# A change to a kernel

A Trainium2 kernel in raw Bass. Each change is traced through the code before it is run; then its result is given, and at the end why.

## The inputs

From the reference program:

~~~python
kernel_name = 'mk_cond_seq_d1_seqx_r4_557c2a'
_drawn_inputs = setup_inputs
def setup_inputs(seed: int=0):
    np.random.seed(seed)
    _w = jnp.asarray
    def _rec_inputs():
        import jax
        import jax.numpy as jnp
        _rk = jax.random.key(seed)
        x = -1.528e-05 + 0.9999 * jax.random.normal(jax.random.fold_in(_rk, 1), (64, 64, 512), jnp.float32)
        _lenS = 64 - jax.random.randint(jax.random.fold_in(_rk, 7), (64,), 0, max(1, 64 // 4) + 1, jnp.int32)
        _lenS2 = 64 - jax.random.randint(jax.random.fold_in(_rk, 8), (64,), 0, max(1, 64 // 4) + 1, jnp.int32)
        itok_B_1_2 = jax.random.randint(jax.random.fold_in(_rk, 11), (64,), 1, 3, jnp.int32)
        return (x, itok_B_1_2)
    x, itok_B_1_2 = _rec_inputs()
    def _L0_cond_setup():
        import jax, jax.numpy as jnp
        import numpy as np
        B, S, H = (8, 512, 512)
        BN = 256
        E = 3
        LN_EPS = 1e-05
        key = jax.random.key(seed)
        ks = jax.random.split(key, 8)
        stream = jax.random.randint(ks[0], (B,), 0, E, dtype=jnp.int32)
        hidden_states = jax.random.normal(ks[1], (B, S, H), dtype=jnp.float32)
        W_down = jax.random.normal(ks[2], (E, H, BN), dtype=jnp.float32) * 0.02
        b_down = jnp.zeros((E, BN), dtype=jnp.float32)
        W_up = jax.random.normal(ks[3], (E, BN, H), dtype=jnp.float32) * 0.02
        b_up = jnp.zeros((E, H), dtype=jnp.float32)
        ln_w = jnp.ones((E, H), dtype=jnp.float32)
        ln_b = jnp.zeros((E, H), dtype=jnp.float32)
        return {'stream': stream, 'hidden_states': hidden_states, 'W_down': W_down, 'b_down': b_down, 'W_up': W_up, 'b_up': b_up, 'ln_w': ln_w, 'ln_b': ln_b}
    _L0_cond_all = _L0_cond_setup()
    _L0_cond_in = {k: v for k, v in _L0_cond_all.items() if k in ('W_down', 'b_down', 'W_up', 'b_up', 'ln_w', 'ln_b')}
    del _L0_cond_all
    return {'x': x, 'itok_B_1_2': itok_B_1_2, 'L0_cond_W_down': _L0_cond_in['W_down'], 'L0_cond_b_down': _L0_cond_in['b_down'], 'L0_cond_W_up': _L0_cond_in['W_up'], 'L0_cond_b_up': _L0_cond_in['b_up'], 'L0_cond_ln_w': _L0_cond_in['ln_w'], 'L0_cond_ln_b': _L0_cond_in['ln_b']}
def setup_inputs(seed=0):
    import zlib
    import numpy as np
    out = dict(_drawn_inputs(seed))
    spreads = {'L0_cond_b_down': (0.0, 0.413),
     'L0_cond_b_up': (0.0, 0.1),
     'L0_cond_ln_w': (1.0, 0.2),
     'L0_cond_ln_b': (0.0, 0.1)}
    factors = {}
    for name, (base, spread) in spreads.items():
        noise = np.random.default_rng([zlib.crc32(name.encode()), seed]).standard_normal(out[name].shape)
        drawn = base * np.exp(spread * noise) if base else spread * noise
        out[name] = jnp.asarray(drawn.astype(out[name].dtype))
    for name, factor in factors.items():
        out[name] = (out[name] * factor).astype(out[name].dtype)
    return out
~~~

## The kernel

This version passes the check below.

~~~python
from contextlib import ExitStack
import concourse.bass as bass
from concourse import mybir
F32 = mybir.dt.float32
F32R = mybir.dt.float32r
I32 = mybir.dt.int32
ALU = mybir.AluOpType
ACT = mybir.ActivationFunctionType
P = 128
LN_EPS = 1e-5
def adapter_program(nc, x, itok, w_down, b_down, w_up, b_up, ln_w, ln_b, out):
    B, S, H = x.shape
    E, _, BN = w_down.shape
    assert 2 * S == P and H % P == 0 and BN % P == 0 and B & (B - 1) == 0
    assert E == 3
    KH = H // P
    KB = BN // P
    TILES = (B + E - 1) // 2
    SLOTS = 2 * TILES
    RANGE = 1 << (E * B - 1).bit_length()
    assert RANGE * SLOTS < 2 ** 24
    TO_EVEN = 1.5 * 2 ** 24
    FAR = 8
    DEEP = 4
    PAR = 2
    UNROLL = FAR
    STORE_A_LAG = FAR + 6
    STORE_B_LAG = 5
    WARM_UPS_BEFORE, WARM_UPS_AFTER = 11, 3
    with ExitStack() as ctx:
        def sb(name, shape, dt=F32):
            return ctx.enter_context(nc.sbuf_tensor(name, shape, dt))
        def ps(name, shape, dt=F32):
            return ctx.enter_context(nc.psum_tensor(name, shape, dt))
        def sem(name):
            return ctx.enter_context(nc.semaphore(name))
        ident = sb("ident", [P, P])
        half_neg = sb("half_neg", [P, 1])
        gelu_junk = sb("gelu_junk", [P, 1])
        before = sb("before", [B, B])
        slot_row = sb("slot_row", [B, SLOTS])
        batch_col = sb("batch_col", [B, 1])
        wd = sb("wd", [P, E, KH, BN])
        wd_hi = sb("wd_hi", [P, E * KH * BN], F32R)
        wd_lo = sb("wd_lo", [P, E * KH * BN], F32R)
        wu = sb("wu", [P, E, KB, H])
        wu_hi = sb("wu_hi", [P, E * KB * H], F32R)
        wu_lo = sb("wu_lo", [P, E * KB * H], F32R)
        bd_rows = sb("bd_rows", [P, E * BN])
        bu_rows = sb("bu_rows", [P, E * H])
        lnw_rows = sb("lnw_rows", [P, E * H])
        lnb_rows = sb("lnb_rows", [P, E * H])
        itok_all_i = sb("itok_all_i", [B, B], I32)
        itok_all = sb("itok_all", [B, B])
        itok_own = sb("itok_own", [B, 1])
        own_only = sb("own_only", [B, B])
        same_before = sb("same_before", [B, B])
        rank = sb("rank", [B, 1])
        of_expert = sb("of_expert", [B, E - 1, B])
        count = sb("count", [B, E - 1])
        even_count = sb("even_count", [B, E - 1])
        behind = sb("behind", [B, E - 1])
        slots_before = sb("slots_before", [B, E - 1])
        ahead = sb("ahead", [B, 1])
        pos = sb("pos", [B, 1])
        code = sb("code", [B, 1])
        key_col = sb("key_col", [B, 1])
        onehot = sb("onehot", [B, SLOTS])
        zero_row = sb("zero_row", [1, SLOTS])
        key_filled = sb("key_filled", [1, 1 + SLOTS], I32)
        key_f = sb("key_f", [1, 1 + SLOTS])
        slot_batch = sb("slot_batch", [1, SLOTS], I32)
        slot_batch_f = sb("slot_batch_f", [1, SLOTS])
        slot_same = sb("slot_same", [1, SLOTS])
        slot_store = sb("slot_store", [1, SLOTS], I32)
        io_table = sb("io_table", [1, 3 * (TILES + STORE_A_LAG)], I32)
        tile_expert = sb("tile_expert", [1, TILES], I32)
        x_sb = sb("x_sb", [P, FAR, H])
        xb = sb("xb", [P, DEEP, H])
        xT_hi = sb("xT_hi", [P, PAR, KH * P], F32R)
        xT_lo = sb("xT_lo", [P, PAR, KH * P], F32R)
        hb = sb("hb", [P, PAR, BN])
        g = sb("g", [P, PAR, BN])
        gT_hi = sb("gT_hi", [P, PAR, KB * P], F32R)
        gT_lo = sb("gT_lo", [P, PAR, KB * P], F32R)
        r = sb("r", [P, DEEP, H])
        r_sum = sb("r_sum", [P, DEEP])
        r_nmean = sb("r_nmean", [P, DEEP])
        sq_junk = sb("sq_junk", [P, H])
        sq_sum = sb("sq_sum", [P, DEEP])
        var_eps = sb("var_eps", [P, DEEP])
        rstd = sb("rstd", [P, DEEP])
        centred = sb("centred", [P, PAR, H])
        scaled = sb("scaled", [P, DEEP, H])
        res = sb("res", [P, FAR, H])
        xT_ps = [ps(f"xT_ps{i}", [P, KH * P]) for i in range(PAR)]
        h_ps = [ps(f"h_ps{i}", [P, 512]) for i in range(PAR)]
        gT_ps = [ps(f"gT_ps{i}", [P, 512]) for i in range(PAR)]
        y_ps = [ps(f"y_ps{i}", [P, H]) for i in range(PAR)]
        key_ps = gT_ps[1]
        itok_in = sem("itok_in")
        wd_in = [sem(f"wd_in{e}") for e in range(E)]
        wu_in = [sem(f"wu_in{e}") for e in range(E)]
        bd_in = sem("bd_in")
        bu_in = sem("bu_in")
        lnw_in = sem("lnw_in")
        lnb_in = sem("lnb_in")
        const_raw = sem("const_raw")
        const_ready = sem("const_ready")
        sorting = sem("sorting")
        key_ready = sem("key_ready")
        slots_ready = sem("slots_ready")
        w_hi_ready = sem("w_hi_ready")
        wd_lo_ready = sem("wd_lo_ready")
        wu_lo_ready = sem("wu_lo_ready")
        x_in = [sem(f"x_in{i}") for i in range(FAR)]
        xT_ready = sem("xT_ready")
        xhi_ready = sem("xhi_ready")
        xlo_ready = sem("xlo_ready")
        h_ready = sem("h_ready")
        hb_ready = sem("hb_ready")
        g_ready = sem("g_ready")
        gT_ready = sem("gT_ready")
        ghi_ready = sem("ghi_ready")
        glo_ready = sem("glo_ready")
        y_ready = sem("y_ready")
        xb_ready = sem("xb_ready")
        r_ready = sem("r_ready")
        nmean_ready = sem("nmean_ready")
        sq_ready = sem("sq_ready")
        var_ready = sem("var_ready")
        rstd_ready = sem("rstd_ready")
        centred_ready = sem("centred_ready")
        scaled_ready = sem("scaled_ready")
        last_scaled = sem("last_scaled")
        res_ready = sem("res_ready")
        stored = [sem(f"stored{i}") for i in range(FAR)]
        def ds(start, n):
            return bass.ds(start, n)
        def expert_of(eng, t):
            return nc.values_load(tile_expert[0:1, ds(t, 1)], engines=[eng.engine], min_val=0, max_val=E - 1,
                                  skip_runtime_bounds_check_because="the sort clamps the experts")
        def landed_count(t, c):
            return 32 * (t // FAR + 1) if isinstance(t, int) else t * (32 // FAR) + 32 - (32 // FAR) * (c % FAR)
        def tiles(eng, step, first, last):
            whole = (last + 1 - first) // UNROLL
            with eng.Fori(0, whole) as k:
                for c in range(UNROLL):
                    step(k * UNROLL + (first + c), (first + c) % UNROLL)
            for t in range(first + whole * UNROLL, last + 1):
                step(t, t % UNROLL)
        def from_tile(t, n):
            return not isinstance(t, int) or t >= n
        def exists(t):
            return not isinstance(t, int) or 0 <= t < TILES
        def rows_of(vector, rows):
            flat = vector if len(vector.shape) == 1 else vector.rearrange("e n -> (e n)")
            return flat.rearrange("(a n) -> a n", a=1).broadcast_to([rows, flat.shape[0]])
        def load_w_down(eng, e):
            eng.dma_start(wd[:, e, :, :], w_down[e].rearrange("(c p) n -> p c n", p=P)).then_inc(wd_in[e], 16)
        def load_w_up(eng, e):
            eng.dma_start(wu[:, e, :, :], w_up[e].rearrange("(c p) n -> p c n", p=P)).then_inc(wu_in[e], 16)
        def w_down_low(eng, e):
            part = slice(e * KH * BN, (e + 1) * KH * BN)
            return eng.tensor_tensor(wd_lo[:, part], wd[:, e, :, :].rearrange("p c n -> p (c n)"),
                                     wd_hi[:, part].bitcast(F32), ALU.subtract)
        def w_up_low(eng, e):
            part = slice(e * KB * H, (e + 1) * KB * H)
            return eng.tensor_tensor(wu_lo[:, part], wu[:, e, :, :].rearrange("p c n -> p (c n)"),
                                     wu_hi[:, part].bitcast(F32), ALU.subtract)
        block = ctx.enter_context(nc.Block())
        @block.sync
        def _(sp):
            sp.dma_start(itok_all_i[:], rows_of(itok, B)).then_inc(itok_in, 16)
            load_w_down(sp, 1)
            load_w_up(sp, 0)
            sp.wait_ge(slots_ready, 2)
            io_regs = [sp.alloc_register(f"io{i}") for i in range(3)]
            def entries(t, first, n):
                sp.reg_load(io_regs[:n], io_table[0:1, ds(3 * t + first, n)])
                return [sp.snap(reg, min_val=0, max_val=B - 1) for reg in io_regs[:n]]
            def load(t, c, batches):
                if from_tile(t, FAR):
                    sp.wait_ge(xT_ready, t - FAR + 1)
                    sp.wait_ge(xb_ready, t - FAR + 1)
                for half in range(2):
                    batch = x[ds(batches[half], 1), :, :].rearrange("a s h -> (a s) h")
                    sp.dma_start(x_sb[half * S:(half + 1) * S, c % FAR, :], batch).then_inc(x_in[c % FAR], 16)
            def store(t, c, batch):
                sp.wait_ge(res_ready, t + 1)
                sp.dma_start(out[ds(batch, 1), :, :].rearrange("a s h -> (a s) h"), res[0:S, c % FAR, :],
                             bounds_check="skip_entire_dma").then_inc(stored[c % FAR], 16)
            load(0, 0, entries(0, 0, 2))
            load_w_up(sp, 1)
            load(1, 1, entries(1, 0, 2))
            sp.dma_start(bd_rows[:], rows_of(b_down, P)).then_inc(bd_in, 16)
            load_w_up(sp, 2)
            load(2, 2, entries(2, 0, 2))
            sp.dma_start(bu_rows[:], rows_of(b_up, P)).then_inc(bu_in, 16)
            load(3, 3, entries(3, 0, 2))
            load(4, 4, entries(4, 0, 2))
            sp.dma_start(lnw_rows[:], rows_of(ln_w, P)).then_inc(lnw_in, 16)
            load(5, 5, entries(5, 0, 2))
            load(6, 6, entries(6, 0, 2))
            sp.dma_start(lnb_rows[:], rows_of(ln_b, P)).then_inc(lnb_in, 16)
            for t in range(7, STORE_A_LAG):
                load(t, t, entries(t, 0, 2))
            sp.wait_ge(slots_ready, 3)
            def body(t, c):
                batch_a, batch_b, out_a = entries(t, 0, 3)
                load(t, c, (batch_a, batch_b))
                store(t - STORE_A_LAG, c - STORE_A_LAG, out_a)
            tiles(sp, body, STORE_A_LAG, TILES - 1)
            for t in range(TILES - STORE_A_LAG, TILES):
                store(t, t, *entries(t + STORE_A_LAG, 2, 1))
            for i in range(FAR):
                sp.wait_ge(stored[i], 32 * len(range(i, TILES, FAR)))
        @block.gpsimd
        def _(pool):
            pool.memset(ident[:], 0.0).then_inc(const_raw, 1)
            pool.memset(before[:], 0.0).then_inc(const_raw, 1)
            pool.memset(half_neg[:], -0.5).then_inc(const_ready, 1)
            pool.iota(slot_row[:], pattern=[[1, SLOTS]], base=0, channel_multiplier=0,
                      allow_small_or_imprecise_dtypes=True).then_inc(const_ready, 1)
            pool.iota(batch_col[:], pattern=[[0, 1]], base=0, channel_multiplier=1,
                      allow_small_or_imprecise_dtypes=True).then_inc(const_ready, 1)
            pool.wait_ge(const_raw, 2)
            pool.affine_select(out=before[:], in_=before[:], compare_op=ALU.is_ge, fill=1.0, base=0,
                               pattern=[[1, B]], channel_multiplier=-1).then_inc(const_ready, 1)
            pool.affine_select(out=ident[:], in_=ident[:], compare_op=ALU.not_equal, fill=1.0, base=0,
                               pattern=[[-1, P]], channel_multiplier=1).then_inc(const_ready, 1)
            for e in range(E - 1):
                pool.wait_ge(w_hi_ready, e + 1)
                w_down_low(pool, e).then_inc(wd_lo_ready, 1)
            pool.wait_ge(w_hi_ready, E + 2)
            w_up_low(pool, 1).then_inc(wu_lo_ready, 1)
            pool.wait_ge(slots_ready, 2)
            def add_bias(t, c):
                e = expert_of(pool, t)
                pool.wait_ge(x_in[c % FAR], landed_count(t, c))
                if from_tile(t, DEEP):
                    pool.wait_ge(r_ready, t - DEEP + 1)
                pool.tensor_tensor(xb[:, c % DEEP, :], x_sb[:, c % FAR, :], bu_rows[:, ds(e * H, H)],
                                   ALU.add).then_inc(xb_ready, 1)
            def power(t, c):
                pool.wait_ge(var_ready, t + 1)
                pool.tensor_tensor(rstd[:, c % DEEP:c % DEEP + 1], var_eps[:, c % DEEP:c % DEEP + 1], half_neg[:],
                                   ALU.pow).then_inc(rstd_ready, 1)
            def scale(t, c):
                e = expert_of(pool, t)
                pool.wait_ge(centred_ready, t + 1)
                if from_tile(t, DEEP):
                    pool.wait_ge(res_ready, t - DEEP + 1)
                pool.tensor_tensor(scaled[:, c % DEEP, :], centred[:, c % PAR, :], lnw_rows[:, ds(e * H, H)],
                                   ALU.mult).then_inc(scaled_ready, 1)
            pool.wait_ge(bu_in, 16)
            for t in range(DEEP):
                add_bias(t, t)
            pool.wait_ge(lnw_in, 16)
            def body(t, c):
                scale(t, c)
                power(t, c)
                add_bias(t + DEEP, c + DEEP)
            for t in range(DEEP + 1):
                body(t, t)
            tiles(pool, body, DEEP + 1, TILES - 1 - DEEP)
            for t in range(TILES - DEEP, TILES):
                if t < TILES - 2:
                    scale(t, t)
                power(t, t)
        @block.scalar
        def _(act):
            load_w_down(act, 0)
            load_w_down(act, 2)
            act.wait_ge(const_ready, 1)
            act.activation(gelu_junk[:], half_neg[:], ACT.Gelu)
            def store(t, c):
                batch = nc.values_load(slot_store[0:1, ds(2 * t + 1, 1)], engines=[act.engine], min_val=0,
                                       max_val=B - 1, skip_runtime_bounds_check_because="the DMA checks it: beyond B - 1 it skips")
                act.wait_ge(res_ready, t + 1)
                act.dma_start(out[ds(batch, 1), :, :].rearrange("a s h -> (a s) h"), res[S:P, c % FAR, :],
                              bounds_check="skip_entire_dma").then_inc(stored[c % FAR], 16)
            def x_hi(t, c):
                act.wait_ge(xT_ready, t + 1)
                act.copy(xT_hi[:, c % PAR, :], xT_ps[c % PAR][:]).then_inc(xhi_ready, 1)
            def gelu(t, c):
                act.wait_ge(hb_ready, t + 1)
                act.activation(g[:, c % PAR, :], hb[:, c % PAR, :], ACT.Gelu).then_inc(g_ready, 1)
            def g_hi(t, c):
                act.wait_ge(gT_ready, t + 1)
                act.copy(gT_hi[:, c % PAR, :], gT_ps[c % PAR][:, 0:BN]).then_inc(ghi_ready, 1)
            def square(t, c):
                act.wait_ge(nmean_ready, t + 1)
                if from_tile(t, 1):
                    act.wait_ge(sq_ready, t)
                act.activation(sq_junk[:], r[:, c % DEEP, :], ACT.Square, bias=r_nmean[:, c % DEEP:c % DEEP + 1],
                               accum_out=sq_sum[:, c % DEEP:c % DEEP + 1]).then_inc(sq_ready, 1)
            def centre(t, c):
                act.wait_ge(nmean_ready, t + 1)
                if from_tile(t, PAR):
                    act.wait_ge(scaled_ready, t - PAR + 1)
                act.activation(centred[:, c % PAR, :], r[:, c % DEEP, :], ACT.Identity,
                               bias=r_nmean[:, c % DEEP:c % DEEP + 1]).then_inc(centred_ready, 1)
            for e in range(E):
                act.wait_ge(wd_in[e], 16)
                act.copy(wd_hi[:, e * KH * BN:(e + 1) * KH * BN],
                         wd[:, e, :, :].rearrange("p c n -> p (c n)")).then_inc(w_hi_ready, 1)
            def wu_high(e):
                act.wait_ge(wu_in[e], 16)
                act.copy(wu_hi[:, e * KB * H:(e + 1) * KB * H],
                         wu[:, e, :, :].rearrange("p c n -> p (c n)")).then_inc(w_hi_ready, 1)
            wu_high(0)
            x_hi(0, 0)
            wu_high(1)
            x_hi(1, 1)
            gelu(0, 0)
            wu_high(2)
            g_hi(0, 0)
            x_hi(2, 2)
            def body(t, c):
                if from_tile(t, 2):
                    g_hi(t - 1, c - 1)
                if from_tile(t, STORE_B_LAG):
                    store(t - STORE_B_LAG, c - STORE_B_LAG)
                if from_tile(t, 2):
                    square(t - 2, c - 2)
                gelu(t, c)
                x_hi(t + 2, c + 2)
                if from_tile(t, 2):
                    centre(t - 2, c - 2)
            act.wait_ge(slots_ready, 3)
            for t in range(1, STORE_B_LAG + 2):
                body(t, t)
            tiles(act, body, STORE_B_LAG + 2, TILES - 3)
            last = TILES - 1
            g_hi(last - 2, last - 2)
            store(last - 6, last - 6)
            square(last - 3, last - 3)
            gelu(last - 1, last - 1)
            centre(last - 3, last - 3)
            g_hi(last - 1, last - 1)
            store(last - 5, last - 5)
            square(last - 2, last - 2)
            gelu(last, last)
            centre(last - 2, last - 2)
            g_hi(last, last)
            store(last - 4, last - 4)
            square(last - 1, last - 1)
            store(last - 3, last - 3)
            square(last, last)
            for t in range(last - 2, TILES):
                store(t, t)
        @block.vector
        def _(dve):
            steps = [0]
            def link(ins):
                steps[0] += 1
                ins.then_inc(sorting, 1)
                dve.wait_ge(sorting, steps[0])
            dve.memset(key_filled[0:1, 0:1], -1)
            dve.memset(zero_row[:], 0.0)
            dve.wait_ge(const_ready, 5)
            dve.wait_ge(itok_in, 16)
            link(dve.tensor_scalar(itok_all[:], itok_all_i[:], 0.0, float(E - 1), ALU.max, ALU.min))
            link(dve.scalar_tensor_tensor(out=own_only[:], in0=itok_all[:], scalar=1.0, in1=ident[0:B, 0:B],
                                          op0=ALU.mult, op1=ALU.mult, accum_out=itok_own[:]))
            dve.scalar_tensor_tensor(out=same_before[:], in0=itok_all[:], scalar=itok_own[:], in1=before[:],
                                     op0=ALU.is_equal, op1=ALU.mult, accum_out=rank[:])
            for e in range(E - 1):
                dve.tensor_scalar(behind[:, e:e + 1], itok_own[:], float(e + 1), None, ALU.is_ge)
            for e in range(E - 1):
                last = dve.tensor_scalar(of_expert[:, e, :], itok_all[:], float(e), None, ALU.is_equal, ALU.add,
                                         accum_out=count[:, e:e + 1])
            link(last)
            link(dve.tensor_scalar(even_count[:], count[:], 0.5, TO_EVEN, ALU.add, ALU.add))
            dve.tensor_scalar(code[:], itok_own[:], float(B), batch_col[:], ALU.mult, ALU.add)
            link(dve.scalar_tensor_tensor(out=slots_before[:], in0=even_count[:], scalar=-TO_EVEN, in1=behind[:],
                                          op0=ALU.add, op1=ALU.mult, accum_out=ahead[:]))
            link(dve.tensor_tensor(pos[:], rank[:], ahead[:], ALU.add))
            dve.tensor_scalar(key_col[:], pos[:], float(RANGE), code[:], ALU.mult, ALU.add)
            dve.tensor_scalar(onehot[:], slot_row[:], pos[:], None, ALU.is_equal).then_inc(key_ready, 1)
            dve.wait_ge(key_ready, 2)
            link(dve.tensor_tensor_scan(key_filled[:, 1:1 + SLOTS], key_ps[0:1, 0:SLOTS], zero_row[:], 0.0,
                                        ALU.max, ALU.max))
            io_view = io_table[:].rearrange("p (t n) -> p t n", n=3)
            dve.tensor_scalar(io_view[:, 0:TILES, 0:2], key_filled[:, 1:1 + SLOTS].rearrange("p (t n) -> p t n", n=2),
                              B - 1, None, ALU.bitwise_and).then_inc(slots_ready, 1)
            dve.tensor_scalar(tile_expert[:], key_filled[:, 1:1 + SLOTS:2], B.bit_length() - 1, RANGE // B - 1,
                              ALU.logical_shift_right, ALU.bitwise_and).then_inc(slots_ready, 1)
            dve.tensor_copy(key_f[:], key_filled[:])
            link(dve.tensor_scalar(slot_batch[:], key_filled[:, 1:1 + SLOTS], B - 1, None, ALU.bitwise_and))
            link(dve.tensor_copy(slot_batch_f[:], slot_batch[:]))
            link(dve.tensor_tensor(slot_same[:], key_f[:, 1:1 + SLOTS], key_f[:, 0:SLOTS], ALU.is_equal))
            link(dve.scalar_tensor_tensor(out=slot_store[:], in0=slot_same[:], scalar=float(B), in1=slot_batch_f[:],
                                     op0=ALU.mult, op1=ALU.add))
            dve.tensor_copy(io_view[:, STORE_A_LAG:, 2], slot_store[:, 0:SLOTS:2]).then_inc(slots_ready, 1)
            dve.wait_ge(w_hi_ready, E)
            w_down_low(dve, E - 1).then_inc(wd_lo_ready, 1)
            def x_lo(t, c):
                dve.wait_ge(xhi_ready, t + 1)
                dve.tensor_tensor(xT_lo[:, c % PAR, :], xT_ps[c % PAR][:], xT_hi[:, c % PAR, :].bitcast(F32),
                                  ALU.subtract).then_inc(xlo_ready, 1)
            def down_bias(t, c):
                e = expert_of(dve, t)
                dve.wait_ge(h_ready, t + 1)
                dve.tensor_tensor(hb[:, c % PAR, :], h_ps[c % PAR][:, 0:BN], bd_rows[:, ds(e * BN, BN)],
                                  ALU.add).then_inc(hb_ready, 1)
            def g_lo(t, c):
                dve.wait_ge(ghi_ready, t + 1)
                dve.tensor_tensor(gT_lo[:, c % PAR, :], gT_ps[c % PAR][:, 0:BN], gT_hi[:, c % PAR, :].bitcast(F32),
                                  ALU.subtract).then_inc(glo_ready, 1)
            def residual(t, c):
                dve.wait_ge(y_ready, t + 1)
                dve.wait_ge(xb_ready, t + 1)
                dve.scalar_tensor_tensor(out=r[:, c % DEEP, :], in0=y_ps[c % PAR][:], scalar=1.0,
                                         in1=xb[:, c % DEEP, :], op0=ALU.mult, op1=ALU.add,
                                         accum_out=r_sum[:, c % DEEP:c % DEEP + 1]).then_inc(r_ready, 1)
            def minus_mean(t, c):
                dve.wait_ge(r_ready, t + 1)
                dve.tensor_scalar(r_nmean[:, c % DEEP:c % DEEP + 1], r_sum[:, c % DEEP:c % DEEP + 1], -1.0 / H, None,
                                  ALU.mult).then_inc(nmean_ready, 1)
            def variance(t, c):
                dve.wait_ge(sq_ready, t + 1)
                dve.tensor_scalar(var_eps[:, c % DEEP:c % DEEP + 1], sq_sum[:, c % DEEP:c % DEEP + 1], 1.0 / H, LN_EPS,
                                  ALU.mult, ALU.add).then_inc(var_ready, 1)
            def scale_last(t):
                e = expert_of(dve, t)
                dve.wait_ge(nmean_ready, t + 1)
                dve.wait_ge(res_ready, t - DEEP + 1)
                dve.scalar_tensor_tensor(out=scaled[:, t % DEEP, :], in0=r[:, t % DEEP, :],
                                         scalar=r_nmean[:, t % DEEP:t % DEEP + 1], in1=lnw_rows[:, ds(e * H, H)],
                                         op0=ALU.add, op1=ALU.mult).then_inc(last_scaled, 1)
            def shift(t, c):
                if isinstance(t, int) and t == 0:
                    dve.wait_ge(lnb_in, 16)
                e = expert_of(dve, t)
                if isinstance(t, int) and t >= TILES - 2:
                    dve.wait_ge(last_scaled, t - (TILES - 2) + 1)
                else:
                    dve.wait_ge(scaled_ready, t + 1)
                dve.wait_ge(rstd_ready, t + 1)
                if from_tile(t, FAR):
                    dve.wait_ge(stored[c % FAR], landed_count(t - FAR, c))
                dve.scalar_tensor_tensor(out=res[:, c % FAR, :], in0=scaled[:, c % DEEP, :],
                                         scalar=rstd[:, c % DEEP:c % DEEP + 1], in1=lnb_rows[:, ds(e * H, H)],
                                         op0=ALU.mult, op1=ALU.add).then_inc(res_ready, 1)
            def wu_low(e):
                dve.wait_ge(w_hi_ready, E + e + 1)
                w_up_low(dve, e).then_inc(wu_lo_ready, 1)
            x_lo(0, 0)
            wu_low(0)
            dve.wait_ge(bd_in, 16)
            down_bias(0, 0)
            x_lo(1, 1)
            wu_low(2)
            g_lo(0, 0)
            down_bias(1, 1)
            x_lo(2, 2)
            def body(t, c):
                if exists(t - 1):
                    residual(t - 1, c - 1)
                if exists(t - 2):
                    variance(t - 2, c - 2)
                if exists(t):
                    g_lo(t, c)
                if exists(t - 1):
                    minus_mean(t - 1, c - 1)
                if exists(t + 1):
                    down_bias(t + 1, c + 1)
                if exists(t + 2):
                    x_lo(t + 2, c + 2)
                if exists(t - 3):
                    shift(t - 3, c - 3)
            for t in range(1, 11):
                body(t, t % UNROLL)
            tiles(dve, body, 11, TILES - 3)
            body(TILES - 2, TILES - 2)
            last = TILES - 1
            shift(last - 3, last - 3)
            residual(last - 1, last - 1)
            variance(last - 2, last - 2)
            g_lo(last, last)
            minus_mean(last - 1, last - 1)
            scale_last(last - 1)
            shift(last - 2, last - 2)
            variance(last - 1, last - 1)
            residual(last, last)
            minus_mean(last, last)
            shift(last - 1, last - 1)
            scale_last(last)
            variance(last, last)
            shift(last, last)
        @block.tensor
        def _(pe):
            pe.wait_ge(key_ready, 1)
            pe.matmul(key_ps[0:1, 0:SLOTS], key_col[:], onehot[:], start=True, stop=True).then_inc(key_ready, 1)
            def warm_up(times):
                for _ in range(times):
                    pe.matmul(h_ps[1][:, 0:P], ident[:], ident[:], start=True, stop=True)
            warm_up(WARM_UPS_BEFORE)
            expert_regs = [pe.alloc_register(f"expert{i}") for i in range(2)]
            def experts_from(t):
                pe.reg_load(expert_regs, tile_expert[0:1, ds(t, 2)])
                return [pe.snap(reg, min_val=0, max_val=E - 1) for reg in expert_regs]
            def transpose_x(t, c):
                pe.wait_ge(x_in[c % FAR], landed_count(t, c))
                for k in range(KH):
                    chunk = slice(k * P, (k + 1) * P)
                    mm = pe.transpose(xT_ps[c % PAR][:, chunk], x_sb[:, c % FAR, chunk], ident[:])
                mm.then_inc(xT_ready, 1)
            def down(t, c, e):
                w0 = e * (KH * BN)
                pe.wait_ge(xhi_ready, t + 1)
                h = h_ps[c % PAR][:, 0:BN]
                for x_half, w_half in ((xT_hi, wd_hi), (xT_hi, wd_lo), (xT_lo, wd_hi)):
                    if x_half is xT_lo:
                        pe.wait_ge(xlo_ready, t + 1)
                    for k in range(KH):
                        mm = pe.matmul(h, x_half[:, c % PAR, k * P:(k + 1) * P], w_half[:, ds(w0 + k * BN, BN)],
                                       start=(w_half is wd_hi and x_half is xT_hi and k == 0),
                                       stop=(x_half is xT_lo and k == KH - 1))
                mm.then_inc(h_ready, 1)
            def transpose_g(t, c):
                pe.wait_ge(g_ready, t + 1)
                for k in range(KB):
                    mm = pe.transpose(gT_ps[c % PAR][:, k * P:(k + 1) * P], g[:, c % PAR, k * P:(k + 1) * P], ident[:])
                mm.then_inc(gT_ready, 1)
            def up(t, c, e):
                w0 = e * (KB * H)
                if from_tile(t, PAR):
                    pe.wait_ge(r_ready, t - PAR + 1)
                pe.wait_ge(ghi_ready, t + 1)
                if isinstance(t, int) and t == 0:
                    pe.wait_ge(w_hi_ready, 2 * E)
                for n, (g_half, w_half) in enumerate(((gT_hi, wu_hi), (gT_hi, wu_lo), (gT_lo, wu_hi))):
                    if isinstance(t, int) and t == 0 and n == 1:
                        pe.wait_ge(wu_lo_ready, E)
                    if g_half is gT_lo:
                        pe.wait_ge(glo_ready, t + 1)
                    for k in range(KB):
                        mm = pe.matmul(y_ps[c % PAR][:], g_half[:, c % PAR, k * P:(k + 1) * P],
                                       w_half[:, ds(w0 + k * H, H)], start=(n == 0 and k == 0),
                                       stop=(n == 2 and k == KB - 1))
                mm.then_inc(y_ready, 1)
            pe.wait_ge(slots_ready, 2)
            transpose_x(0, 0)
            warm_up(WARM_UPS_AFTER)
            pe.wait_ge(wd_lo_ready, E)
            down(0, 0, expert_of(pe, 0))
            transpose_x(1, 1)
            e0, e1 = experts_from(0)
            transpose_g(0, 0)
            down(1, 1, e1)
            transpose_x(2, 2)
            up(0, 0, e0)
            transpose_x(3, 3)
            def body(t, c):
                e_up, e_down = experts_from(t)
                transpose_g(t, c)
                down(t + 1, c + 1, e_down)
                if exists(t + 3):
                    transpose_x(t + 3, c + 3)
                up(t, c, e_up)
            body(1, 1)
            tiles(pe, body, 2, TILES - 4)
            body(TILES - 3, TILES - 3)
            body(TILES - 2, TILES - 2)
            e_up = expert_of(pe, TILES - 1)
            transpose_g(TILES - 1, TILES - 1)
            up(TILES - 1, TILES - 1, e_up)
_INS = ['x', 'itok_B_1_2', 'L0_cond_W_down', 'L0_cond_b_down', 'L0_cond_W_up', 'L0_cond_b_up', 'L0_cond_ln_w',
        'L0_cond_ln_b']
def kernel(**inputs):
    import numpy as _np
    import concourse.bacc as _bacc
    from concourse import mybir as _mybir
    from concourse.bass_utils import run_bass_kernel_spmd as _run
    nc = _bacc.Bacc("TRN2", target_bir_lowering=False, num_devices=1)
    arrays, args = {}, []
    for name in _INS:
        a = _np.ascontiguousarray(inputs[name])
        arrays[f"in_{name}_dram"] = a
        args.append(nc.dram_tensor(f"in_{name}_dram", a.shape, _mybir.dt.from_np(a.dtype), kind="ExternalInput").ap())
    shape = inputs['x'].shape
    args.append(nc.dram_tensor("out_dram", shape, _mybir.dt.float32, kind="ExternalOutput").ap())
    adapter_program(nc, *args)
    r = _run(nc, [arrays], core_ids=[0])
    return r.results[0]["out_dram"]
~~~

## The check

Each version is built for the chip and then run in the instruction-level simulator with its race detector on. The run must end, and the outputs must be finite and agree with the reference within bounds. A version can fail by a data race, a semaphore race, a deadlock, NaN or inf, wrong values, a read of memory that it has not written, or a refusal by the build. The simulator fills memory that was never written with NaN and refuses most reads of bytes that still belong to an earlier tile.

## Change 1, to the kernel above

~~~diff
--- before.py
+++ after.py
@@ -175,6 +175,7 @@
             load_w_down(sp, 1)
             load_w_up(sp, 0)
             sp.wait_ge(slots_ready, 2)
+            last_regs = [sp.alloc_register(f"last{i}") for i in range(5)]
             io_regs = [sp.alloc_register(f"io{i}") for i in range(3)]
             def entries(t, first, n):
                 sp.reg_load(io_regs[:n], io_table[0:1, ds(3 * t + first, n)])
@@ -211,8 +212,11 @@
                 load(t, c, (batch_a, batch_b))
                 store(t - STORE_A_LAG, c - STORE_A_LAG, out_a)
             tiles(sp, body, STORE_A_LAG, TILES - 1)
-            for t in range(TILES - STORE_A_LAG, TILES):
+            sp.reg_load(last_regs, slot_store[0:1, SLOTS - 6:SLOTS - 1])
+            for t in range(TILES - STORE_A_LAG, TILES - 3):
                 store(t, t, *entries(t + STORE_A_LAG, 2, 1))
+            for i in range(3):
+                store(TILES - 3 + i, TILES - 3 + i, sp.snap(last_regs[2 * i], min_val=0, max_val=B - 1))
             for i in range(FAR):
                 sp.wait_ge(stored[i], 32 * len(range(i, TILES, FAR)))
         @block.gpsimd
@@ -274,9 +278,13 @@
             load_w_down(act, 2)
             act.wait_ge(const_ready, 1)
             act.activation(gelu_junk[:], half_neg[:], ACT.Gelu)
-            def store(t, c):
-                batch = nc.values_load(slot_store[0:1, ds(2 * t + 1, 1)], engines=[act.engine], min_val=0,
-                                       max_val=B - 1, skip_runtime_bounds_check_because="the DMA checks it: beyond B - 1 it skips")
+            def place(t):
+                return nc.values_load(slot_store[0:1, ds(2 * t + 1, 1)], engines=[act.engine], min_val=0,
+                                      max_val=B - 1,
+                                      skip_runtime_bounds_check_because="the DMA skips what is beyond B - 1")
+            def store(t, c, batch=None):
+                if batch is None:
+                    batch = place(t)
                 act.wait_ge(res_ready, t + 1)
                 act.dma_start(out[ds(batch, 1), :, :].rearrange("a s h -> (a s) h"), res[S:P, c % FAR, :],
                               bounds_check="skip_entire_dma").then_inc(stored[c % FAR], 16)
@@ -329,27 +337,28 @@
                 if from_tile(t, 2):
                     centre(t - 2, c - 2)
             act.wait_ge(slots_ready, 3)
+            last_places = [place(t) for t in range(TILES - 3, TILES)]
             for t in range(1, STORE_B_LAG + 2):
                 body(t, t)
             tiles(act, body, STORE_B_LAG + 2, TILES - 3)
             last = TILES - 1
             g_hi(last - 2, last - 2)
-            store(last - 6, last - 6)
             square(last - 3, last - 3)
             gelu(last - 1, last - 1)
             centre(last - 3, last - 3)
             g_hi(last - 1, last - 1)
-            store(last - 5, last - 5)
+            store(last - 6, last - 6)
+            centre(last - 2, last - 2)
             square(last - 2, last - 2)
             gelu(last, last)
-            centre(last - 2, last - 2)
+            store(last - 5, last - 5)
             g_hi(last, last)
             store(last - 4, last - 4)
             square(last - 1, last - 1)
             store(last - 3, last - 3)
             square(last, last)
-            for t in range(last - 2, TILES):
-                store(t, t)
+            for t, batch in zip(range(TILES - 3, TILES), last_places):
+                store(t, t, batch)
         @block.vector
         def _(dve):
             steps = [0]
@@ -394,6 +403,8 @@
             link(dve.scalar_tensor_tensor(out=slot_store[:], in0=slot_same[:], scalar=float(B), in1=slot_batch_f[:],
                                      op0=ALU.mult, op1=ALU.add))
             dve.tensor_copy(io_view[:, STORE_A_LAG:, 2], slot_store[:, 0:SLOTS:2]).then_inc(slots_ready, 1)
+            dve.wait_ge(slots_ready, 3)
+            e_last = [expert_of(dve, TILES - 1 - i) for i in range(3)]
             dve.wait_ge(w_hi_ready, E)
             w_down_low(dve, E - 1).then_inc(wd_lo_ready, 1)
             def x_lo(t, c):
@@ -423,17 +434,17 @@
                 dve.wait_ge(sq_ready, t + 1)
                 dve.tensor_scalar(var_eps[:, c % DEEP:c % DEEP + 1], sq_sum[:, c % DEEP:c % DEEP + 1], 1.0 / H, LN_EPS,
                                   ALU.mult, ALU.add).then_inc(var_ready, 1)
-            def scale_last(t):
-                e = expert_of(dve, t)
+            def scale_last(t, e):
                 dve.wait_ge(nmean_ready, t + 1)
                 dve.wait_ge(res_ready, t - DEEP + 1)
                 dve.scalar_tensor_tensor(out=scaled[:, t % DEEP, :], in0=r[:, t % DEEP, :],
                                          scalar=r_nmean[:, t % DEEP:t % DEEP + 1], in1=lnw_rows[:, ds(e * H, H)],
                                          op0=ALU.add, op1=ALU.mult).then_inc(last_scaled, 1)
-            def shift(t, c):
+            def shift(t, c, e=None):
                 if isinstance(t, int) and t == 0:
                     dve.wait_ge(lnb_in, 16)
-                e = expert_of(dve, t)
+                if e is None:
+                    e = expert_of(dve, t)
                 if isinstance(t, int) and t >= TILES - 2:
                     dve.wait_ge(last_scaled, t - (TILES - 2) + 1)
                 else:
@@ -476,20 +487,20 @@
             tiles(dve, body, 11, TILES - 3)
             body(TILES - 2, TILES - 2)
             last = TILES - 1
-            shift(last - 3, last - 3)
             residual(last - 1, last - 1)
             variance(last - 2, last - 2)
+            shift(last - 3, last - 3)
+            minus_mean(last - 1, last - 1)
             g_lo(last, last)
-            minus_mean(last - 1, last - 1)
-            scale_last(last - 1)
-            shift(last - 2, last - 2)
+            scale_last(last - 1, e_last[1])
+            shift(last - 2, last - 2, e_last[2])
             variance(last - 1, last - 1)
             residual(last, last)
             minus_mean(last, last)
-            shift(last - 1, last - 1)
-            scale_last(last)
+            shift(last - 1, last - 1, e_last[1])
             variance(last, last)
-            shift(last, last)
+            scale_last(last, e_last[0])
+            shift(last, last, e_last[0])
         @block.tensor
         def _(pe):
             pe.wait_ge(key_ready, 1)
~~~

### Trace

1. Diff in order.
 - SP: five registers `last_regs`; one `reg_load` of `slot_store[0:1, SLOTS - 6:SLOTS - 1]`; the last three A stores take `last_regs[2 * i]` instead of `io_table`.
 - ACT: `place(t)` split out of `store`; three places loaded early into `last_places`; the tail moves `store(last - 6)`, `store(last - 5)` and `centre(last - 2)`.
 - DVE setup: a wait on `slots_ready` 3 and three early loads `e_last`.
 - DVE helpers: `scale_last` and `shift` take `e`.
 - DVE tail: `shift(last - 3)` moves behind two steps; `minus_mean`/`g_lo` and `variance`/`scale_last` swap.

2. Numbers: B=64, E=3, so TILES=(64+2)//2=33 and SLOTS=66; last=32; FAR=8, DEEP=4, PAR=2.

3. SP indices. The slice is 60:65, five words for five registers. Registers 0, 2 and 4 hold slots 60, 62 and 64. The old path read `io_table` column 2 at row t+14, which the `tensor_copy` fills from `slot_store[0:1, 2t]`: slots 60, 62, 64 for t=30, 31, 32. The values are the same. A value of 64 or more marks a slot to skip; the old `entries` also snapped with `max_val=B - 1`, and `bounds_check="skip_entire_dma"` remains on the store.

4. Is `slot_store` written before SP reads it? Its writer is wrapped in `link`, so DVE waits for its completion, then issues the `tensor_copy` with the third `slots_ready` increment. SP has executed `sp.wait_ge(slots_ready, 3)` before the loop. Nothing rewrites `slot_store` or `last_regs`, so the snaps cannot go stale.

5. ACT `last_places`: the loads follow `act.wait_ge(slots_ready, 3)` and address slots 61, 63, 65. The zip pairs them with tiles 30, 31, 32 in order. `batch=None` keeps every other call on `place(t)`.

6. DVE `e_last`: entries are tiles 32, 31, 30. Uses are `scale_last(31, e_last[1])`, `shift(30, e_last[2])`, `shift(31, e_last[1])`, `scale_last(32, e_last[0])`, `shift(32, e_last[0])`; each matches. The added `dve.wait_ge(slots_ready, 3)` waits only for increments of earlier DVE instructions, which need no later DVE step. It also orders the register load behind the `tile_expert` write, which carries increment 2.

7. Coverage of the ACT tail. The loop ends with body(30): g_hi(29), store(25), square(28), gelu(30), x_hi(32), centre(28). The new tail is g_hi 30, square 29, gelu 31, centre 29, g_hi 31, store 26, centre 30, square 30, gelu 32, store 27, g_hi 32, store 28, square 31, store 29, square 32, stores 30 to 32. Each appears once, and each counter's producers stay in tile order. `stored` totals are unchanged.

8. Can the DVE tail block? DVE finishes body(31): residual 30, variance 29, g_lo 31, minus_mean 30, down_bias 32, shift 28. variance(29) needs `sq_ready` 30; square(29) needs `nmean_ready` 30 from body(30). g_lo(31) needs g_hi(31), behind gelu(31), whose bias came in body(30), and centre(29), which wants `scaled_ready` 28, so scale(27). That scale needs `res_ready` 24. None needs a later DVE step.

9. Now residual(31) before shift(29). It needs `y_ready` 32: up(31) wants `ghi_ready` 32, `glo_ready` 32 and `r_ready` 30, all supplied. `xb_ready` 32 comes from Pool body(27). variance(30) needs square(30), behind store(26), which wants `res_ready` 27 (shift(26), body(29)), and centre(30), which wants `nmean_ready` 31 from body(31) and `scaled_ready` 29, so scale(28) with `res_ready` 25. shift(29) then needs scale(29), with centre(29) and `res_ready` 26, and power(29), with `var_ready` 30. All exist.

10. minus_mean(31) follows residual(31). g_lo(32) needs g_hi(32), behind store(27) with `res_ready` 28 and gelu(32) with `hb_ready` 33 from body(31). scale_last(31) wants `res_ready` 28. shift(30) wants scale(30): centre(30) and `res_ready` 27; and power(30): `var_ready` 31. variance(31) wants square(31), behind store(28), `res_ready` 29, met by body(31). residual(32) wants up(32): `glo_ready` 33, `r_ready` 31. variance(32) wants square(32), behind store(29) with `res_ready` 30, from shift(29). shift(31) has `last_scaled` 1 and `rstd_ready` 32. shift(32) has `last_scaled` 2 and `rstd_ready` 33. No cycle appears.

11. Does a moved write overtake a reader?
 - centre(30) writes `centred` slot 0, last read by scale(28); its wait for `scaled_ready` 29 covers that. It itself waits for `nmean_ready` 31, so preceding square(30) does not matter; both read `r` slot 2.
 - residual(31) writes `r` slot 3, last read by square(27) and centre(27). DVE already passed `sq_ready` 30, so square(29) completed, and centre(27) came before it on ACT, whose queue the Trainium skill's PSUM page calls strict FIFO.
 - minus_mean(31) writes `r_nmean` slot 3: same readers, same closure.
 - variance(30) writes `var_eps` slot 2, last read by power(26); shift(26) waited for `rstd_ready` 27 in body(29).
 - power(30) writes `rstd` slot 2, read by shift(26), earlier on DVE than the variance(30) it waits for. power(32) writes slot 0, read by shift(28) in body(31), before variance(32).
 - square(30) writes `sq_sum` slot 2; variance(26) precedes minus_mean(30).

12. `scaled`: scale_last(31) writes slot 3 and its `res_ready` 28 wait shows shift(27) done. scale_last(32) writes slot 0; `res_ready` 29 shows shift(28) done. Swapping variance(32) in front of scale_last(32) shares no bytes: one touches `var_eps` and `sq_sum`, the other `scaled`, `r`, `r_nmean` and `lnw_rows`.

13. gT buffers: g_lo(32) writes `gT_lo` slot 0, read by up(30). g_lo waits for `ghi_ready` 33, behind transpose_g(32), issued after up(30) on PE, where the skill's TensorE page says matmuls complete in program order. `gT_ps[0]` is read by g_hi(32) and then, after its increment, by g_lo(32): no overlapping access.

14. `res`: shift(29) to shift(32) keep `stored` waits for tiles 21 to 24. ACT stores those in bodies 26 to 29, and SP in order in its tail; the totals 96, 96, 96 and 128 match `landed_count`.

15. Registers: five on SP, three held on ACT and three on DVE across the loops. Whether a five-register load or this pressure is refused cannot be read from the lines; three-register loads already build. The counts are small.

16. Forecast: a pass. The riskiest new access is residual(31) and variance(30) ahead of shift(29); it closes because square(30) and centre(30) need `nmean_ready` 31, `res_ready` 27 and `scaled_ready` 29, all supplied without shift(29). Residual doubt lies with register handling in the build.

Verdict before the run: it passes the check (chance of passing: 85 in 100).

### Result

The version passed the check.

## Why change 1 passed

A near version read memory that it had not written, or went out of bounds:

~~~text
RuntimeError: Attempt to read data for sbuf tensor io_table (id: 45) accessed memory that's partially uninitialized
~~~

From that version to this one (the hunks that bear on the fault; 6 others are left out):

~~~diff
--- before.py
+++ after.py
@@ -176,5 +176,6 @@
             load_w_up(sp, 0)
             sp.wait_ge(slots_ready, 2)
-            io_regs = [sp.alloc_register(f"io{i}") for i in range(7)]
+            last_regs = [sp.alloc_register(f"last{i}") for i in range(5)]
+            io_regs = [sp.alloc_register(f"io{i}") for i in range(3)]
             def entries(t, first, n):
                 sp.reg_load(io_regs[:n], io_table[0:1, ds(3 * t + first, n)])
@@ -212,9 +213,9 @@
                 store(t - STORE_A_LAG, c - STORE_A_LAG, out_a)
             tiles(sp, body, STORE_A_LAG, TILES - 1)
+            sp.reg_load(last_regs, slot_store[0:1, SLOTS - 6:SLOTS - 1])
             for t in range(TILES - STORE_A_LAG, TILES - 3):
                 store(t, t, *entries(t + STORE_A_LAG, 2, 1))
-            places = entries(TILES - 3 + STORE_A_LAG, 2, 7)[::3]
-            for t, batch in zip(range(TILES - 3, TILES), places):
-                store(t, t, batch)
+            for i in range(3):
+                store(TILES - 3 + i, TILES - 3 + i, sp.snap(last_regs[2 * i], min_val=0, max_val=B - 1))
             for i in range(FAR):
                 sp.wait_ge(stored[i], 32 * len(range(i, TILES, FAR)))
~~~

The likeliest break is the SP tail load of several store places in one `reg_load`. The rule, from the check's text and the message: every word a load covers must have been written, even when its register is never used.

The near version called `entries(TILES - 3 + STORE_A_LAG, 2, 7)[::3]`. It starts at 3*(30+14)+2 = 134 and covers words 134 to 140 of the 141-word `io_table`. Words 134, 137 and 140 are column 2 of rows 44 to 46, written by the `tensor_copy` into `io_view[:, STORE_A_LAG:, 2]`. Words 135, 136, 138 and 139 are columns 0 and 1 of rows 45 and 46, but `io_view[:, 0:TILES, 0:2]` fills only rows 0 to 32. The message names `io_table` as "partially uninitialized", which fits this load.

This version loads `slot_store[0:1, SLOTS - 6:SLOTS - 1]`, words 60 to 64. The linked `scalar_tensor_tensor` writes all 66 words, and `sp.wait_ge(slots_ready, 3)` stands before the load. Registers 0, 2 and 4 give slots 60, 62 and 64, the same values column 2 holds. The remaining single-word `entries(t + STORE_A_LAG, 2, 1)` calls touch column 2 alone.

The reordered ACT and DVE tails keep their waits, and the run ended.

On a chip. No chip run of this version is shown, and a pass in the simulator leaves that open.

The trace in hindsight. Steps 3 and 4 decided it: the five-word slice matches the five registers, lies inside the 66 written words, selects slots 60, 62 and 64, and is read after the third `slots_ready` increment. Steps 8 to 10 rightly found no cycle in the moved tail, and step 11 the readers behind the moved writes that it names. Step 15 left open whether the five-register load and the registers held on ACT and DVE would build; the result settles both for this build.

To carry over. When single register loads are merged into one load spanning a strided table, check that every word in the span was written, the unused gap words included; the source's written range must cover the whole slice.
